# A change to a kernel

A Trainium2 kernel in raw Bass. Each change is traced through the code before it is run; then its result is given, and at the end why.

## The inputs

The reference program's inputs, by name, type and shape:

~~~text
r_x: float32 [1024, 2048]
ids: int32 [1024, 4]
tbl_0: float32 [1000000, 4]
tbl_1: float32 [10000, 4]
tbl_2: float32 [10000, 4]
tbl_3: float32 [100000, 4]
W_top1: float32 [2560, 512]
b_top1: float32 [512]
W_top2: float32 [512, 256]
b_top2: float32 [256]
W_top3: float32 [256, 1]
L0_rec_er_W1: float32 [2048, 2048]
L0_rec_er_b1: float32 [2048]
L0_rec_er_g1: float32 [2048]
L0_rec_er_be1: float32 [2048]
L0_rec_er_W2: float32 [2048, 2048]
L0_rec_er_b2: float32 [2048]
L0_rec_ei_W1: float32 [2048, 2048]
L0_rec_ei_b1: float32 [2048]
L0_rec_ei_g1: float32 [2048]
L0_rec_ei_be1: float32 [2048]
L0_rec_ei_W2: float32 [2048, 2048]
L0_rec_ei_b2: float32 [2048]
L0_rec_Wq_r: float32 [512, 512]
L0_rec_bq_r: float32 [512]
L0_rec_Wq_i: float32 [512, 512]
L0_rec_bq_i: float32 [512]
L0_rec_Wk_r: float32 [512, 512]
L0_rec_bk_r: float32 [512]
L0_rec_Wk_i: float32 [512, 512]
L0_rec_bk_i: float32 [512]
L0_rec_Wv_r: float32 [512, 512]
L0_rec_bv_r: float32 [512]
L0_rec_Wv_i: float32 [512, 512]
L0_rec_bv_i: float32 [512]
L0_rec_Wo_r: float32 [512, 512]
L0_rec_bo_r: float32 [512]
L0_rec_Wo_i: float32 [512, 512]
L0_rec_bo_i: float32 [512]
L0_rec_int_Wr: float32 [4, 512, 512]
L0_rec_int_Wi: float32 [4, 512, 512]
L0_rec_meas_Mr: float32 [512, 512]
L0_rec_meas_Mi: float32 [512, 512]
L0_rec_post_W: float32 [512, 512]
L0_rec_post_b: float32 [512]
L0_rec_post_g: float32 [512]
L0_rec_post_be: float32 [512]
~~~

## The kernel

This version passes the check below. Parts that the changes do not touch are left out, as marked.

~~~python
from contextlib import ExitStack
import concourse.bass as bass
import concourse.mybir as mybir
F32 = mybir.dt.float32
F32R = mybir.dt.float32r
BF16 = mybir.dt.bfloat16
U32 = mybir.dt.uint32
ACT = mybir.ActivationFunctionType
ALU = mybir.AluOpType
AX = mybir.AxisListType
P = 128
TOK = 1024
IN, HID, D, N, OUT = 2048, 2048, 512, 4, 512
H = 8
HD = D // H
# ... lines 16 to 18 left out
W = 512
TT = TOK // P
BT = 64
GB = P // N
KI = IN // P
KD = D // P
CHUNKS_A = 2 * HID // W + 1
MT = N * D // P
RAW = 4
SPL = 4
COL_B2 = 4 * KI
COL_BC = 4 * KI + 2 * MT
COL_PG = COL_BC + 8 * KD
COL_PBE = COL_PG + KD
COL_BVH = COL_PBE + KD
NCOL = COL_BVH + H
PC_ATT, PC_INT, PC_TOP = 0, 8 * KD, 8 * KD + 2 * N * KD
N_TOP = 2 * KD + KD + KD + KD // 2
NPIECE = PC_TOP + N_TOP
def split3(mm, out, ahi, alo, bhi, blo, first, last):
    mm(out, ahi, bhi, start=first, stop=False)
    mm(out, ahi, blo, start=False, stop=False)
    return mm(out, alo, bhi, start=False, stop=last)
class Stage:
    def __init__(self, nc, tag):
        self.nc, self.tag, self.ctx = nc, tag, ExitStack()
    def sb(self, name, shape, dt=F32):
        return self.ctx.enter_context(self.nc.sbuf_tensor(f"{self.tag}_{name}", shape, dt))
    def sem(self, name):
        return self.ctx.enter_context(self.nc.semaphore(f"{self.tag}_{name}"))
def phase_constants(nc, g):
    s = Stage(nc, "c")
    with s.ctx:
        zeroed = s.sem("zeroed")
        made = s.sem("made")
        cols_in = s.sem("cols_in")
        block = s.ctx.enter_context(nc.Block())
        @block.sync
        def _(sp):
            sp.dma_start(g.cols[:, :], g.cols_in).then_inc(cols_in, 16)
            sp.wait_ge(cols_in, 16)
        @block.gpsimd
        def _(pool):
            pool.memset(g.ident[:, :], 0.0).then_inc(zeroed, 1)
            pool.memset(g.mask[:, :, :], 0.0).then_inc(zeroed, 1)
            pool.memset(g.eps_ln[:, :], LN_EPS).then_inc(zeroed, 1)
            pool.memset(g.tiny[:, :], TINY).then_inc(zeroed, 1)
            pool.memset(g.tiny_hd[:, :], TINY / HD).then_inc(zeroed, 1)
            pool.memset(g.none[:, :], 0.0).then_inc(zeroed, 1)
            pool.wait_ge(zeroed, 6)
            pool.affine_select(out=g.ident[:, :], in_=g.ident[:, :], compare_op=ALU.not_equal, fill=1.0, base=0,
                               pattern=[[-1, P]], channel_multiplier=1).then_inc(made, 1)
            for q in range(N):
                pool.wait_ge(made, q + 1)
                pool.affine_select(out=g.mask[:, :, :], in_=g.mask[:, :, :], compare_op=ALU.not_equal, fill=1.0,
                                   base=-GB * q, pattern=[[0, N], [-1, GB]], channel_multiplier=1).then_inc(made, 1)
            pool.wait_ge(made, N + 1)
def phase_first_layers(nc, g):
    s = Stage(nc, "a")
    XRAW = 4
    with s.ctx:
        xraw = s.sb("xraw", [P, XRAW, TOK])
        xhi = s.sb("xhi", [P, KI, TOK], F32R)
        xlo = s.sb("xlo", [P, KI, TOK], F32R)
        wraw = s.sb("wraw", [P, RAW, W])
        whi = s.sb("whi", [P, SPL, W], F32R)
        wlo = s.sb("wlo", [P, SPL, W], F32R)
        bias = s.sb("bias", [P, CHUNKS_A * W])
        hst = s.sb("hst", [P, TT, W])
        x_loaded = [s.sem(f"x_loaded{i}") for i in range(XRAW)]
        x_hi = s.sem("x_hi")
        x_split = s.sem("x_split")
        w_loaded = [s.sem(f"w_loaded{i}") for i in range(RAW)]
        w_hi = s.sem("w_hi")
        w_split = s.sem("w_split")
        w_used = s.sem("w_used")
        bank_full = s.sem("bank_full")
        bank_read = s.sem("bank_read")
        stats_done = s.sem("stats_done")
        bias_in = s.sem("bias_in")
        stored = [s.sem(f"stored{i}") for i in range(TT)]
        block = s.ctx.enter_context(nc.Block())
        @block.sync
        def _(sp):
            sp.dma_start(bias[:, :], g.row1.rearrange("c n -> (c n)").partition_broadcast(P)).then_inc(bias_in, 16)
            with sp.Fori(0, CHUNKS_A) as c:
                for k in range(KI):
                    sp.wait_ge(w_split, c * KI + (k + 1))
                    sp.dma_start(wraw[:, k % RAW, :], g.w_first[c, k]).then_inc(w_loaded[k % RAW], 16)
        @block.gpsimd
        def _(pool):
            for k in range(KI):
                if k >= XRAW:
                    pool.wait_ge(x_split, k - XRAW + 1)
                pool.dma_start(xraw[:, k % XRAW, :], g.x_t[k]).then_inc(x_loaded[k % XRAW], 16)
            with pool.Fori(0, CHUNKS_A) as c:
                for t in range(TT):
                    pool.wait_ge(bank_read, c * TT + (TT + t + 1))
                    pool.dma_start(g.h_scr[c, t], hst[:, t, :]).then_inc(stored[t], 16)
# ... lines 118 to 121 left out
        def _(act):
# ... lines 123 to 134 left out
        def _(dve):
# ... lines 136 to 188 left out
def phase_second_layers(nc, g):
# ... lines 190 to 193 left out
    with s.ctx:
# ... lines 195 to 197 left out
        whi = s.sb("whi", [P, SPL, 2, 256], F32R)
        wlo = s.sb("wlo", [P, SPL, 2, 256], F32R)
# ... lines 200 to 210 left out
        w_loaded = [s.sem(f"w_loaded{i}") for i in range(RAW)]
        w_hi = s.sem("w_hi")
        w_split = s.sem("w_split")
        w_used = s.sem("w_used")
# ... lines 215 to 225 left out
        block = s.ctx.enter_context(nc.Block())
        acc = [g.ps[:, 4 + i, :] for i in range(4)]
        @block.sync
        def _(sp):
            with sp.Fori(0, 2 * CH) as c:
                for j in range(ST):
                    sp.wait_ge(w_split, c * ST + (j + 1))
                    sp.dma_start(wraw[:, j % RAW, :], g.w_second[c, j]).then_inc(w_loaded[j % RAW], 16)
        @block.gpsimd
        def _(pool):
            def load_h(br, j):
                pool.wait_ge(turned, br * KI + (2 * j + 2))
                src = g.h_scr[br * 4 + j // 2, :, :, (j % 2) * HW:(j % 2) * HW + HW]
                pool.dma_start(hl[:, j % 2, :, :], src.rearrange("t p f -> p t f")).then_inc(h_loaded[j % 2], 16)
            load_h(0, 0)
            load_h(0, 1)
            for br in range(2):
                for j in range(2, ST):
                    load_h(br, j)
                if br == 0:
                    load_h(1, 0)
                    load_h(1, 1)
                with pool.Fori(0, KD) as k:
                    for pair in range(2):
                        for half in range(2):
                            for h, t, done, sent in ((0, shi, s_hi, st_hi), (1, slo, s_split, st_lo)):
                                pool.wait_ge(done, br * (4 * CH) + k * 8 + (4 * pair + 2 * half + 2 + 4 * h))
                                dst = g.s_scr.rearrange(
                                        "e h c p k n b -> p e h c k (n b)")[
                                    :, br:br + 1, h, half * (W // GB):(half + 1) * (W // GB), bass.ds(k, 1),
                                    2 * pair * GB:2 * pair * GB + 2 * GB]
                                pool.dma_start(dst.rearrange("p e c k x -> p (e c k) x"),
                                               t[:, half, :, :, :].bitcast(F32).rearrange("p c n b -> p c (n b)")).then_inc(
# ... lines 259 to 263 left out
        def _(act):
# ... lines 265 to 269 left out
            def s_high(br, c):
                for b in range(4):
# ... lines 272 to 275 left out
                    act.activation(shi[:, b // 2, :, b % 2, :], acc[b].rearrange("p (g b) -> p g b", b=GB), ACT.Identity,
                                   bias=b2[:, b % 2:b % 2 + 1]).then_inc(s_hi, 1)
# ... lines 278 to 371 left out
        def _(pe):
            def turn(br, k):
                pe.wait_ge(h_normed, br * ST + (k // 2 + 1))
                pe.wait_ge(gelu_done, br * KI + (k + 1))
                for t in range(TT):
                    m = pe.transpose(g.ps[:, 2 * (k % 2) + t // 4, (t % 4) * P:(t % 4 + 1) * P],
                                     hl[:, (k // 2) % 2, t, (k % 2) * P:(k % 2 + 1) * P], g.ident[:, :])
                m.then_inc(turned, 1)
            def multiply(cc, j, br=None):
# ... lines 381 to 383 left out
                for b in range(4):
# ... lines 385 to 387 left out
                    for i in range(2):
                        k = 2 * j + i
                        cols = slice(half * W, half * W + W)
                        mm = split3(pe.matmul, acc[b], whi[:, j % SPL, i, m * P:(m + 1) * P],
# ... lines 392 to 419 left out
def phase_attention(nc, g):
    s = Stage(nc, "t")
    NB = TOK // BT
    C = N * BT
    NG = BT // GB
    GH = NG * 2
    NP = 8 * KD
    TR = 6
    M_Q, M_K, M_V, M_O = 0, 2, 4, 6
    with s.ctx:
        wraw = s.sb("wraw", [P, 2, W])
        whi = s.sb("whi", [P, NP, W], F32R)
        wlo = s.sb("wlo", [P, NP, W], F32R)
        sx = s.sb("sx", [P, 2, 2, NG, KD, P], F32R)
        qs = s.sb("qs", [P, 2, 2, C])
        ks = s.sb("ks", [P, 2, 2, 2, C])
        v = s.sb("v", [P, NG, H, 2, HD])
        sq = s.sb("sq", [P, 2, W])
# ... lines 438 to 444 stand in the diff
        ahi, alo = at[:, 0], at[:, 1]
        w_loaded = [s.sem(f"w_loaded{i}") for i in range(TR)]
        w_hi = s.sem("w_hi")
        w_split = s.sem("w_split")
        s_loaded = [s.sem(f"s_loaded{e}") for e in range(2)]
        projected = s.sem("projected")
        q_read = s.sem("q_read")
        k_read = s.sem("k_read")
        v_full = s.sem("v_full")
# ... lines 454 to 462 stand in the diff
        o_hi = s.sem("o_hi")
        o_split = s.sem("o_split")
        wo_full = s.sem("wo_full")
        a_hi = s.sem("a_hi")
# ... lines 467 to 473 stand in the diff
                return wraw[:, i, :]
            return at[:, (i - 2) // 2, (i - 2) % 2].rearrange("p e c -> p (e c)").bitcast(F32)
        def half(h):
            return slice(h * HD, (h + 1) * HD)
        def bcol(mat, m, rows=slice(0, P)):
            return g.cols[rows, COL_BC + mat * KD + m:COL_BC + mat * KD + m + 1]
        def by_group(ap):
            return ap.rearrange("p (g n b) -> p g n b", g=NG, n=N)
# ... lines 482 to 499 stand in the diff
                    for e in range(2):
                        for h, t in enumerate((ahi, alo)):
# ... lines 502 to 652 stand in the diff
            def a_low(b, m):
                dve.wait_ge(stored[m % 2], b * 128 + 64 * (m // 2 + 1))
                dve.wait_ge(a_hi, b * 8 + (2 * m + 2))
# ... lines 656 to 749 stand in the diff
            def project_out(b, alone=False):
                pe.wait_ge(w_split, NP)
# ... lines 752 to 758 stand in the diff
                        pe.wait_ge(a_split, b * 8 + (2 * m - 2))
# ... lines 760 to 796 stand in the diff
    NP = 2 * N * KD
    TR = 2 * N
    LEAST = 1e-34
    FLOOR = 2e-38
    HELPED = [(0, 1), (0, 2), (1, 2)]
    STEPS = N + 1 + 3 * 2 + 3 * 4 + 1
    with s.ctx:
        whi = s.sb("whi", [P, NP, W], F32R)
        wlo = s.sb("wlo", [P, NP, W], F32R)
# ... lines 806 to 808 left out
        mag = s.sb("mag", [P, N, W])
        inv = s.sb("inv", [P, N, W])
# ... lines 811 to 822 left out
        w_loaded = [s.sem(f"w_loaded{i}") for i in range(TR)]
        w_hi = s.sem("w_hi")
        w_split = s.sem("w_split")
# ... lines 826 to 832 left out
        squared = s.sem("squared")
        summed = s.sem("summed")
        mag_done = s.sem("mag_done")
        unit = s.sem("unit")
# ... lines 837 to 844 left out
        stored = s.sem("stored")
# ... lines 846 to 855 left out
            def store(t):
                sp.wait_ge(scaled, t + 1)
                sp.dma_start(g.sup_scr[bass.ds(t, 1)].rearrange("o p a n -> p (o a n)"),
                             sup[:, :, :].rearrange("p a n -> p (a n)")).then_inc(stored, 16)
# ... lines 860 to 899 left out
            def body(t, first):
                add_squares(t, 0)
                add_squares(t, 1)
                if not first:
                    fold(t - 1, 0)
                add_squares(t, 2)
                if not first:
                    fold(t - 1, 1)
                cosine(t, 0)
                add_squares(t, 3)
                cosine(t, 1)
                cosine(t, 2)
# ... lines 912 to 941 left out
            def magnitude(t, n):
                act.wait_ge(summed, t * N + (n + 1))
                act.activation(zero[:, n, :], mag[:, n, :], ACT.Relu, scale=-1.0 / LEAST, bias=k01[:, 1:2])
                act.activation(mag[:, n, :], mag[:, n, :], ACT.Sqrt, bias=k01[:, 0:1]).then_inc(mag_done, 1)
# ... lines 946 to 1002 left out
                def link(ins):
                    ins.then_inc(chain, 1)
                    done[0] += 1
                    dve.wait_ge(chain, t * STEPS + done[0])
# ... lines 1007 to 1091 left out
def phase_top(nc, g):
    s = Stage(nc, "e")
    R = 256
    NB, NT = TOK // R, R // P
    NP, TR = N_TOP, 8
# ... lines 1097 to 1099 left out
        whi = s.sb("whi", [P, NP, W], F32R)
        wlo = s.sb("wlo", [P, NP, W], F32R)
# ... lines 1102 to 1109 left out
        ahi = s.sb("ahi", [P, KD, R], F32R)
        alo = s.sb("alo", [P, KD, R], F32R)
# ... lines 1112 to 1127 left out
        w_loaded = [s.sem(f"w_loaded{i}") for i in range(TR)]
        row_in, w_hi, w_split = s.sem("row_in"), s.sem("w_hi"), s.sem("w_split")
# ... lines 1130 to 1137 left out
        a_hi, a_split = s.sem("a_hi"), s.sem("a_split")
# ... lines 1139 to 1166 left out
            def body(t):
                sp.wait_ge(s_turned, t * 4)
                sp.dma_start(sup[:, :, :, :, :].rearrange("p t a k n -> p t (a k n)"),
                             g.sup_scr[bass.ds(t * NT, NT)].rearrange("t p a n -> p t (a n)")).then_inc(sup_in, 16)
                sp.wait_ge(r_turned, t * 2)
                sp.dma_start(tx[:, :, :], g.h_scr[CHUNKS_A - 1, bass.ds(t * NT, NT)].rearrange(
                    "t p n -> p t n")).then_inc(tx_in, 16)
# ... lines 1174 to 1235 left out
            def pieces(i0, i1):
                for i in range(i0, i1):
                    act.wait_ge(w_loaded[i % TR], 16 * (i // TR + 1))
                    act.activation(whi[:, i, :], wraw[:, i % TR, :], ACT.Copy).then_inc(w_hi, 1)
            def body(t1, t2):
                if t1 is not None:
                    sup_high(t1)
                if t2 is None:
                    pieces(0, NP)
                if t2 is not None:
                    deviation(t2)
                if t1 is not None:
                    amplitude(t1, 0)
                    amplitude(t1, 1)
                if t2 is not None:
                    gelu(t2)
                if t1 is not None:
                    amplitude(t1, 2)
                    amplitude(t1, 3)
                if t2 is not None:
                    relu(t2)
# ... lines 1257 to 1313 left out
            def pieces(i0, i1):
                for i in range(i0, i1):
                    dve.wait_ge(w_hi, i + 1)
                    dve.tensor_tensor(wlo[:, i, :], wraw[:, i % TR, :], whi[:, i, :].bitcast(F32),
                                      ALU.subtract).then_inc(w_split, 1)
# ... lines 1319 to 1385 left out
            def turn(src, bank, done):
                for q in range(2):
                    for k in (2 * q, 2 * q + 1):
                        for i in range(NT):
                            mm = pe.transpose(g.ps[:, bank + q, (k % 2) * R + i * P:(k % 2) * R + (i + 1) * P],
                                              src[:, i, k * P:(k + 1) * P], g.ident[:, :])
                    mm.then_inc(done, 1)
# ... lines 1393 to 1412 left out
            def body(t1, t2):
                if t1 is not None:
                    turn_sup(t1)
                if t2 is not None:
                    post(t2)
                if t1 is not None:
                    measure(t1, 0)
                    measure(t1, 1)
                if t2 is not None:
                    turn_z(t2)
                if t1 is not None:
                    measure(t1, 2)
                if t2 is not None:
                    top_one(t2)
                if t1 is not None:
                    measure(t1, 3)
                if t2 is not None:
                    turn_r(t2)
                    top_two(t2)
            pipeline(pe, body)
def build(nc, g):
    with ExitStack() as ctx:
        g.ps = ctx.enter_context(nc.psum_tensor("banks", [P, 8, W], F32))
        g.cols = ctx.enter_context(nc.sbuf_tensor("cols", [P, NCOL], F32))
        g.ident = ctx.enter_context(nc.sbuf_tensor("ident", [P, P], F32))
        g.mask = ctx.enter_context(nc.sbuf_tensor("mask", [P, N, GB], F32))
# ... lines 1439 to 1441 left out
        g.tiny_hd = ctx.enter_context(nc.sbuf_tensor("tiny_hd", [P, 1], F32))
        phase_constants(nc, g)
        with nc.sbuf_tensor("stats", [P, CHUNKS_A * TT, 6], F32) as g.stats:
# ... lines 1445 to 1457 left out
    first = [e(b + "_W1").T.reshape(KI, P, 4, W)[:, :, c] for b in ("er", "ei") for c in range(4)]
# ... lines 1459 to 1471 left out
    pieces = []
# ... lines 1473 to 1487 left out
def program(nc, arrays):
    def tensor(name):
        v = arrays[name]
        return nc.dram_tensor(name, v.shape, mybir.dt.from_np(v.dtype), kind="ExternalInput").ap()
    g = Tensors()
    g.x_t, g.w_first, g.row1 = tensor("x_t"), tensor("w_first"), tensor("row1")
    g.w_second, g.cols_in = tensor("w_second"), tensor("cols_in")
# ... lines 1495 to 1498 left out
    g.s_scr = nc.dram_tensor("s_scr", (2, 2, TOK // GB, P, KD, N, GB), F32, kind="Internal").ap()
    g.a_scr = nc.dram_tensor("a_scr", (TOK // BT, N, P, 4, KD, BT), F32, kind="Internal").ap()
# ... lines 1501 to 1511 left out
~~~

## The check

Each version is built for the chip and then run in the instruction-level simulator with its race detector on. The run must end, and the outputs must be finite and agree with the reference within bounds. A version can fail by a data race, a semaphore race, a deadlock, NaN or inf, wrong values, a read of memory that it has not written, or a refusal by the build. The simulator fills memory that was never written with NaN and refuses most reads of bytes that still belong to an earlier tile. The race detector takes semaphore waits and drains, with what follows from them, as order. Queue order serves between TensorE's matmuls and transposes, except in the row-tile case below; on another engine it does not order a compute instruction's write after an earlier compute instruction's read, whatever the distance. It also counts as data races, when nothing orders them, two engines on one PSUM bank and 32-partition quadrant, reads included; two matmuls from different row tiles of one tiling mode into one bank and quadrant; and two Pool instructions in which different Q7 cores both read or both write the same 16 partitions, the cores being counted from each operand's start partition. A wait on an engine's compute instruction covers its earlier compute instructions. Most reads of SBUF or PSUM bytes last written under another tensor's name are refused, padding included.

## Change 1, to the kernel above

~~~diff
--- before.py
+++ after.py
@@ -438,7 +438,13 @@
         m2 = s.sb("m2", [P, W])
         pd = s.sb("pd", [P, GH, N, GB])
         ptl = s.sb("ptl", [P, 2, W])
-        sc = s.sb("sc", [P, 7, GH, N])
+        mg2 = s.sb("mg2", [P, KD, GH, N])
+        mag = s.sb("mag", [P, KD, GH, N])
+        top = s.sb("top", [P, KD, GH])
+        dif = s.sb("dif", [P, KD, GH, N])
+        ex = s.sb("ex", [P, KD, GH, N])
+        tot = s.sb("tot", [P, KD, GH])
+        inv = s.sb("inv", [P, KD, GH])
         ohi = s.sb("ohi", [P, KD, 2, C], F32R)
         olo = s.sb("olo", [P, KD, 2, C], F32R)
         at = s.sb("at", [P, 2, 2, 2, C], F32R)
@@ -454,9 +460,16 @@
         v_read = s.sem("v_read")
         scored = s.sem("scored")
         squared = s.sem("squared")
-        step = s.sem("step")
+        summed = s.sem("summed")
+        masked = s.sem("masked")
+        picked = s.sem("picked")
         mag_done = s.sem("mag_done")
+        top_done = s.sem("top_done")
+        dif_done = s.sem("dif_done")
         exp_done = s.sem("exp_done")
+        tot_done = s.sem("tot_done")
+        inv_done = s.sem("inv_done")
+        pd_made = s.sem("pd_made")
         p_turned = s.sem("p_turned")
         pt_read = s.sem("pt_read")
         mixed = s.sem("mixed")
@@ -467,7 +480,11 @@
         a_split = s.sem("a_split")
         stored = [s.sem(f"stored{i}") for i in range(2)]
         block = s.ctx.enter_context(nc.Block())
-        b_qk, b_sc, b_pt, b_mx = (g.ps[:, 2 * i:2 * i + 2, :] for i in range(4))
+        b_q = g.ps[:, 0, :]
+        b_k = g.ps[:, 1:3, :]
+        b_sc = g.ps[:, 3:5, :]
+        b_pm = g.ps[:, 5, :]
+        b_vo = g.ps[:, 6:8, :]
         def raw(i):
             i %= TR
             if i < 2:
@@ -482,18 +499,17 @@
         def by_state(ap):
             return ap.rearrange("p (n g b) -> p g n b", g=NG, n=N)
         def blocks(eng, body):
-            body(0, True, False)
-            with eng.Fori(1, NB - 1) as b:
-                body(b, False, False)
-            body(NB - 1, False, True)
+            body(0, True)
+            body(1, False)
+            with eng.Fori(2, NB) as b:
+                body(b, False)
         @block.sync
         def _(sp):
-            def load_s(b):
-                for e in range(2):
-                    for h in range(2):
-                        src = g.s_scr[e, h].rearrange("c p k n b -> p c (k n b)")[:, bass.ds(b * NG, NG), :]
-                        sp.dma_start(sx[:, e, h, :, :, :].bitcast(F32).rearrange("p g k c -> p g (k c)"),
-                                     src).then_inc(s_loaded[e], 16)
+            def load_s(b, e):
+                for h in range(2):
+                    src = g.s_scr[e, h].rearrange("c p k n b -> p c (k n b)")[:, bass.ds(b * NG, NG), :]
+                    sp.dma_start(sx[:, e, h, :, :, :].bitcast(F32).rearrange("p g k c -> p g (k c)"),
+                                 src).then_inc(s_loaded[e], 16)
             def store(b):
                 for m in range(KD):
                     sp.wait_ge(a_split, b * 8 + (2 * m + 2))
@@ -502,151 +518,178 @@
                             dst = g.a_scr.rearrange("b n p v k t -> b v k p n t")[bass.ds(b, 1), 2 * e + h, m]
                             sp.dma_start(dst.rearrange("o p n t -> p (o n) t"), t[:, m % 2, e, :].bitcast(F32).rearrange(
                                 "p (n t) -> p n t", n=N)).then_inc(stored[m % 2], 16)
-            def body(b, first, last):
-                if not first:
-                    store(b - 1)
-                if not last:
-                    sp.wait_ge(projected, b * 8 + 8)
-                    sp.wait_ge(v_full, b * 4 + 4)
-                    load_s(b + 1)
+            def reload(b):
+                sp.wait_ge(projected, b * 16 + 16)
+                for e in range(2):
+                    sp.wait_ge(v_full, b * 4 + (2 * e + 2))
+                    load_s(b + 1, e)
             for i in range(2):
                 sp.sem_inc(stored[i], 64)
-            load_s(0)
+            load_s(0, 0)
+            load_s(0, 1)
             for i in range(NP):
                 if i >= TR:
                     sp.wait_ge(w_split, i - TR + 1)
                 sp.dma_start(raw(i), g.w_pieces[PC_ATT + i]).then_inc(w_loaded[i % TR], 16)
-            blocks(sp, body)
+            reload(0)
+            reload(1)
+            store(0)
+            with sp.Fori(2, NB - 1) as b:
+                reload(b)
+                store(b - 1)
+            store(NB - 2)
             store(NB - 1)
             for i in range(2):
                 sp.wait_ge(stored[i], 64 * (2 * NB + 1))
         @block.scalar
         def _(act):
             def q_evac(b, m):
-                act.wait_ge(projected, b * 8 + (2 * m + 1))
                 if not isinstance(b, int) or 4 * b + m >= 2:
                     act.wait_ge(scored, b * 8 + (2 * m - 2))
                 for e in range(2):
+                    act.wait_ge(projected, b * 16 + (4 * m + e + 1))
                     for h in range(2):
-                        ins = act.activation(qs[half(e), m % 2, h, :], b_qk[half(h), 0, e * C:(e + 1) * C], ACT.Identity,
+                        ins = act.activation(qs[half(e), m % 2, h, :], b_q[half(h), e * C:(e + 1) * C], ACT.Identity,
                                              bias=bcol(M_Q + e, m, half(h)))
                     ins.then_inc(q_read, 1)
-            def square(b, m, h):
-                act.wait_ge(scored, b * 8 + (2 * m + h + 1))
-                act.wait_ge(step, b * 32 + 8 * m)
-                act.activation(sq[:, h, :], b_sc[:, h, :], ACT.Square).then_inc(squared, 1)
+            def square(b, m):
+                for h in range(2):
+                    act.wait_ge(scored, b * 8 + (2 * m + h + 1))
+                    if not isinstance(b, int) or 4 * b + m >= 1:
+                        act.wait_ge(summed, b * 4 + m)
+                    act.activation(sq[:, h, :], b_sc[:, h, :], ACT.Square).then_inc(squared, 1)
             def pt_evac(b, m):
                 act.wait_ge(p_turned, b * 4 + (m + 1))
                 if not isinstance(b, int) or 4 * b + m >= 2:
                     act.wait_ge(mixed, b * 4 + (m - 1))
-                act.activation(ptl[:, m % 2, :], b_pt[:, m % 2, :], ACT.Copy).then_inc(pt_read, 1)
+                act.activation(ptl[:, m % 2, :], b_pm, ACT.Copy).then_inc(pt_read, 1)
             def o_high(b, m):
                 act.wait_ge(mixed, b * 4 + (m + 1))
+                if not isinstance(b, int) or b >= 1:
+                    act.wait_ge(wo_full, b * 4)
                 for e in range(2):
                     for h in range(2):
                         x = COL_BVH + 2 * m + h
-                        ins = act.activation(ohi[half(h), m, e, :], b_mx[half(e), m % 2, h * C:(h + 1) * C], ACT.Identity,
+                        ins = act.activation(ohi[half(h), m, e, :], b_pm[half(e), h * C:(h + 1) * C], ACT.Identity,
                                              bias=g.cols[half(e), x:x + 1])
                     ins.then_inc(o_hi, 1)
+            def v_evac(b, i):
+                act.wait_ge(v_full, b * 4 + (i + 1))
+                if not isinstance(b, int) or b >= 1:
+                    act.wait_ge(mixed, b * 4)
+                act.activation(v[:, i % 2, :, i // 2, :], b_vo[:, i % 2, :].rearrange("p (h d) -> p h d", h=H),
+                               ACT.Copy).then_inc(v_read, 1)
+            def magnitude(b):
+                act.wait_ge(picked, b * 4 + 4)
+                if not isinstance(b, int) or b >= 1:
+                    act.wait_ge(dif_done, b)
+                act.activation(mag[:, :, :, :], mg2[:, :, :, :], ACT.Sqrt, scale=1.0 / HD,
+                               bias=g.tiny_hd[:, :]).then_inc(mag_done, 1)
+            def exponent(b):
+                act.wait_ge(dif_done, b + 1)
+                if not isinstance(b, int) or b >= 1:
+                    act.wait_ge(pd_made, b * 4)
+                act.activation(ex[:, :, :, :], dif[:, :, :, :], ACT.Exp).then_inc(exp_done, 1)
             def a_high(b, m):
                 act.wait_ge(wo_full, b * 4 + (m + 1))
                 act.wait_ge(stored[m % 2], b * 128 + 64 * (m // 2 + 1))
                 for e in range(2):
-                    act.activation(by_state(ahi[:, m % 2, e, :]), by_group(b_qk[:, m % 2, e * C:(e + 1) * C]), ACT.Identity,
+                    act.activation(by_state(ahi[:, m % 2, e, :]), by_group(b_vo[:, m % 2, e * C:(e + 1) * C]), ACT.Identity,
                                    bias=bcol(M_O + e, m)).then_inc(a_hi, 1)
-            def before(b, m):
-                return (b, m - 1) if m else (b - 1, KD - 1)
-            def body(b, first, last):
-                for m in range(KD):
-                    if m < KD - 1:
-                        q_evac(b, m + 1)
-                        if not (first and m == 0):
-                            pt_evac(*before(b, m))
-                    if first and m == 0:
-                        pieces(M_V * KD, M_O * KD)
-                    if first and m == 2:
-                        pieces(M_O * KD, NP)
-                    square(b, m, 0)
-                    square(b, m, 1)
-                    if m == KD - 1:
-                        if last:
-                            pt_evac(b, m - 1)
-                        else:
-                            q_evac(b + 1, 0)
-                            pt_evac(b, m - 1)
-                    act.wait_ge(step, b * 32 + (8 * m + 3))
-                    act.activation(sc[:, 1, :, :], sc[:, 0, :, :], ACT.Sqrt, scale=1.0 / HD,
-                                   bias=g.tiny_hd[:, :]).then_inc(mag_done, 1)
-                    act.wait_ge(step, b * 32 + (8 * m + 5))
-                    act.activation(sc[:, 4, :, :], sc[:, 3, :, :], ACT.Exp).then_inc(exp_done, 1)
-                    if not (first and m == 0):
-                        o_high(*before(b, m))
-                    if m == 0:
-                        for i in range(2 * NG):
-                            act.wait_ge(v_full, b * 4 + (i + 1))
-                            act.activation(v[:, i // 2, :, i % 2, :],
-                                           b_qk[:, i % 2, :].rearrange("p (h d) -> p h d", h=H),
-                                           ACT.Copy).then_inc(v_read, 1)
-                        if not first:
-                            for mm in range(KD):
-                                a_high(b - 1, mm)
             def pieces(i0, i1):
                 for i in range(i0, i1):
                     act.wait_ge(w_loaded[i % TR], 16 * (i // TR + 1))
                     act.activation(whi[:, i, :], raw(i), ACT.Copy).then_inc(w_hi, 1)
+            def body(b, first):
+                q_evac(b, 0)
+                for m in range(1, KD):
+                    q_evac(b, m)
+                    if not first:
+                        pt_evac(b - 1, m - 1)
+                    square(b, m - 1)
+                    if not first:
+                        o_high(b - 1, m - 1)
+                    if first and m == 1:
+                        pieces(M_V * KD, M_O * KD)
+                    if first and m == 3:
+                        pieces(M_O * KD, NP)
+                if not first:
+                    pt_evac(b - 1, KD - 1)
+                square(b, KD - 1)
+                if not first:
+                    o_high(b - 1, KD - 1)
+                v_evac(b, 0)
+                magnitude(b)
+                v_evac(b, 1)
+                exponent(b)
+                v_evac(b, 2)
+                v_evac(b, 3)
+                if not first:
+                    for m in range(KD):
+                        a_high(b - 1, m)
             pieces(0, M_V * KD)
-            q_evac(0, 0)
             blocks(act, body)
-            pt_evac(NB - 1, KD - 1)
-            o_high(NB - 1, KD - 1)
+            for m in range(KD):
+                pt_evac(NB - 1, m)
+                o_high(NB - 1, m)
             for m in range(KD):
                 a_high(NB - 1, m)
         @block.vector
         def _(dve):
             def k_evac(b, m):
-                dve.wait_ge(projected, b * 8 + (2 * m + 2))
                 if not isinstance(b, int) or 4 * b + m >= 2:
                     dve.wait_ge(scored, b * 8 + (2 * m - 2))
                 for e, part, at_half, sign in ((0, 0, 0, 1), (0, 1, 1, 1), (1, 0, 1, 1), (1, 1, 0, -1)):
+                    if part == 0:
+                        dve.wait_ge(projected, b * 16 + (4 * m + 2 + e + 1))
                     for h in range(2):
-                        ins = dve.tensor_scalar(ks[half(at_half), m % 2, h, part, :], b_qk[half(h), 1, e * C:(e + 1) * C],
+                        ins = dve.tensor_scalar(ks[half(at_half), m % 2, h, part, :], b_k[half(h), m % 2, e * C:(e + 1) * C],
                                                 bcol(M_K + e, m, half(h)), float(sign), ALU.add, ALU.mult)
                     ins.then_inc(k_read, 1)
-            def softmax(b, m, unit=None):
-                done = [0]
-                def link(ins):
-                    ins.then_inc(step, 1)
-                    done[0] += 1
-                    dve.wait_ge(step, b * 32 + (8 * m + done[0]))
+            def pick(b, m):
                 dve.wait_ge(squared, b * 8 + (2 * m + 2))
                 sqv = sq[:, :, :].rearrange("p h (a c) -> p a h c", a=2)
-                link(dve.tensor_tensor(m2[:, :].rearrange("p (h c) -> p h c", h=2), sqv[:, 0], sqv[:, 1], ALU.add))
+                dve.tensor_tensor(m2[:, :].rearrange("p (h c) -> p h c", h=2), sqv[:, 0], sqv[:, 1], ALU.add).then_inc(summed, 1)
                 sqv = m2[:, :].rearrange("p (g c) -> p g c", g=GH)
                 mask = g.mask[:, :, :].rearrange("p n b -> p (n b)").unsqueeze(1).to_broadcast([P, GH, P])
-                link(dve.tensor_tensor(sqv, sqv, mask, ALU.mult))
-                link(dve.tensor_reduce(sc[:, 0, :, :].rearrange("p g n -> p (g n)"),
-                                       m2[:, :].rearrange("p (x b) -> p x b", b=GB), AX.X, ALU.add))
-                if unit is not None:
-                    k_evac(*unit)
-                dve.wait_ge(mag_done, b * 4 + (m + 1))
-                link(dve.tensor_reduce(sc[:, 2, :, 0], sc[:, 1, :, :], AX.X, ALU.max))
-                link(dve.tensor_tensor(sc[:, 3, :, :], sc[:, 1, :, :],
-                                       sc[:, 2, :, 0:1].to_broadcast([P, GH, N]), ALU.subtract))
-                dve.wait_ge(exp_done, b * 4 + (m + 1))
-                link(dve.tensor_reduce(sc[:, 2, :, 1], sc[:, 4, :, :], AX.X, ALU.add))
-                link(dve.reciprocal(sc[:, 2, :, 2], sc[:, 2, :, 1]))
+                dve.wait_ge(summed, b * 4 + (m + 1))
+                dve.tensor_tensor(sqv, sqv, mask, ALU.mult).then_inc(masked, 1)
+                dve.wait_ge(masked, b * 4 + (m + 1))
+                if not isinstance(b, int) or b >= 1:
+                    dve.wait_ge(mag_done, b)
+                dve.tensor_reduce(mg2[:, m, :, :].rearrange("p g n -> p (g n)"),
+                                  m2[:, :].rearrange("p (x b) -> p x b", b=GB), AX.X, ALU.add).then_inc(picked, 1)
+            def shift(b):
+                dve.wait_ge(mag_done, b + 1)
+                dve.tensor_reduce(top[:, :, :].rearrange("p k g -> p (k g)"),
+                                  mag[:, :, :, :].rearrange("p k g n -> p (k g) n"), AX.X, ALU.max).then_inc(top_done, 1)
+                dve.wait_ge(top_done, b + 1)
+                dve.tensor_tensor(dif[:, :, :, :].rearrange("p k g n -> p (k g) n"),
+                                  mag[:, :, :, :].rearrange("p k g n -> p (k g) n"),
+                                  top[:, :, :].rearrange("p k g -> p (k g)").unsqueeze(2).to_broadcast([P, KD * GH, N]),
+                                  ALU.subtract).then_inc(dif_done, 1)
+            def total(b):
+                dve.wait_ge(exp_done, b + 1)
+                dve.tensor_reduce(tot[:, :, :].rearrange("p k g -> p (k g)"),
+                                  ex[:, :, :, :].rearrange("p k g n -> p (k g) n"), AX.X, ALU.add).then_inc(tot_done, 1)
+                dve.wait_ge(tot_done, b + 1)
+                dve.reciprocal(inv[:, :, :].rearrange("p k g -> p (k g)"),
+                               tot[:, :, :].rearrange("p k g -> p (k g)")).then_inc(inv_done, 1)
+            def spread(b, m):
+                dve.wait_ge(inv_done, b + 1)
+                if not isinstance(b, int) or 4 * b + m >= 1:
+                    dve.wait_ge(p_turned, b * 4 + m)
                 for x in range(GH):
-                    dve.wait_ge(p_turned, b * 4 + m) if x == 0 else None
                     ins = dve.scalar_tensor_tensor(
-                        out=pd[:, x, :, :], in0=sc[:, 4, x, :].unsqueeze(2).to_broadcast([P, N, GB]),
-                        scalar=sc[:, 2, x, 2:3], in1=g.mask[:, :, :], op0=ALU.mult, op1=ALU.mult)
-                ins.then_inc(step, 1)
+                        out=pd[:, x, :, :], in0=ex[:, m, x, :].unsqueeze(2).to_broadcast([P, N, GB]),
+                        scalar=inv[:, m, x:x + 1], in1=g.mask[:, :, :], op0=ALU.mult, op1=ALU.mult)
+                ins.then_inc(pd_made, 1)
             def o_low(b, m):
                 dve.wait_ge(o_hi, b * 8 + (2 * m + 2))
                 for e in range(2):
                     for h in range(2):
                         ins = dve.scalar_tensor_tensor(
-                            out=olo[half(h), m, e, :], in0=b_mx[half(e), m % 2, h * C:(h + 1) * C],
+                            out=olo[half(h), m, e, :], in0=b_pm[half(e), h * C:(h + 1) * C],
                             scalar=bcol(M_V + e, m, half(h)), in1=ohi[half(h), m, e, :].bitcast(F32),
                             op0=ALU.add, op1=ALU.subtract)
                     ins.then_inc(o_split, 1)
@@ -656,94 +699,102 @@
                 for e in range(2):
                     for gr in range(NG):
                         ins = dve.scalar_tensor_tensor(
-                            out=by_state(alo[:, m % 2, e, :])[:, gr], in0=by_group(b_qk[:, m % 2, e * C:(e + 1) * C])[:, gr],
+                            out=by_state(alo[:, m % 2, e, :])[:, gr], in0=by_group(b_vo[:, m % 2, e * C:(e + 1) * C])[:, gr],
                             scalar=bcol(M_O + e, m), in1=by_state(ahi[:, m % 2, e, :].bitcast(F32))[:, gr],
                             op0=ALU.add, op1=ALU.subtract)
                     ins.then_inc(a_split, 1)
-            def before(b, m):
-                return (b, m - 1) if m else (b - 1, KD - 1)
-            def body(b, first, last):
-                for m in range(KD):
-                    if m < KD - 1:
-                        k_evac(b, m + 1)
-                    if first and m == 0:
-                        pieces(M_V * KD, M_O * KD)
-                    if first and m == 2:
-                        pieces(M_O * KD, NP)
-                    softmax(b, m, (b + 1, 0) if m == KD - 1 and not last else None)
-                    if not (first and m == 0):
-                        o_low(*before(b, m))
-                    if m == 0 and not first:
-                        for mm in range(KD):
-                            a_low(b - 1, mm)
             def pieces(i0, i1):
                 for i in range(i0, i1):
                     dve.wait_ge(w_hi, i + 1)
                     dve.tensor_tensor(wlo[:, i, :], raw(i), whi[:, i, :].bitcast(F32),
                                       ALU.subtract).then_inc(w_split, 1)
+            def body(b, first):
+                k_evac(b, 0)
+                for m in range(1, KD):
+                    k_evac(b, m)
+                    pick(b, m - 1)
+                    if not first:
+                        spread(b - 1, m)
+                        o_low(b - 1, m - 1)
+                    if first and m == 1:
+                        pieces(M_V * KD, M_O * KD)
+                    if first and m == 3:
+                        pieces(M_O * KD, NP)
+                pick(b, KD - 1)
+                if not first:
+                    o_low(b - 1, KD - 1)
+                shift(b)
+                total(b)
+                spread(b, 0)
+                if not first:
+                    for m in range(KD):
+                        a_low(b - 1, m)
             pieces(0, M_V * KD)
-            k_evac(0, 0)
             blocks(dve, body)
-            o_low(NB - 1, KD - 1)
+            for m in range(KD):
+                if m < KD - 1:
+                    spread(NB - 1, m + 1)
+                o_low(NB - 1, m)
             for m in range(KD):
                 a_low(NB - 1, m)
         @block.tensor
         def _(pe):
-            def project(b, m, parts=(0, 1)):
-                for i in parts:
-                    pe.wait_ge(w_split, (M_Q, M_K)[i] * KD + 2 * KD)
-                    pe.wait_ge((q_read, k_read)[i], (b * 4 + m) * (2, 4)[i])
-                    if m == 2:
-                        pe.wait_ge(v_read, b * 4 + 4)
-                        if not (isinstance(b, int) and b == 0):
-                            pe.wait_ge(a_split, b * 8 - 2 + 2 * i)
-                    for e in range(2):
-                        pe.wait_ge(s_loaded[e], b * 32 + 32)
-                        for k in range(KD):
-                            w = ((M_Q, M_K)[i] + e) * KD + k
-                            mm = split3(pe.matmul, b_qk[:, i, e * C:(e + 1) * C], whi[:, w, m * P:(m + 1) * P],
-                                        wlo[:, w, m * P:(m + 1) * P], sx[:, e, 0, :, k, :], sx[:, e, 1, :, k, :],
-                                        k == 0, k == KD - 1)
+            def project(b, m, i):
+                pe.wait_ge(w_split, (M_Q, M_K)[i] * KD + 2 * KD)
+                if i == 0:
+                    if not isinstance(b, int) or 4 * b + m >= 1:
+                        pe.wait_ge(q_read, b * 8 + 2 * m)
+                elif not isinstance(b, int) or 4 * b + m >= 2:
+                    pe.wait_ge(k_read, b * 16 + (4 * m - 4))
+                out = b_q if i == 0 else b_k[:, m % 2, :]
+                for e in range(2):
+                    pe.wait_ge(s_loaded[e], b * 32 + 32)
+                    for k in range(KD):
+                        w = ((M_Q, M_K)[i] + e) * KD + k
+                        mm = split3(pe.matmul, out[:, e * C:(e + 1) * C], whi[:, w, m * P:(m + 1) * P],
+                                    wlo[:, w, m * P:(m + 1) * P], sx[:, e, 0, :, k, :], sx[:, e, 1, :, k, :],
+                                    k == 0, k == KD - 1)
                     mm.then_inc(projected, 1)
-            def values(b):
+            def values(b, i):
                 pe.wait_ge(w_split, M_O * KD)
-                for i in range(2 * NG):
-                    gr, e = i // 2, i % 2
-                    if i < 2:
-                        pe.wait_ge((q_read, k_read)[i], (b * 4 + 2) * (2, 4)[i])
-                    else:
-                        pe.wait_ge(v_read, b * 4 + (i - 1))
-                    for k in range(KD):
-                        w = (M_V + e) * KD + k
-                        mm = split3(pe.matmul, b_qk[:, i % 2, :], sx[:, e, 0, gr, k, :], sx[:, e, 1, gr, k, :],
-                                    whi[:, w, :], wlo[:, w, :], k == 0, k == KD - 1)
-                    mm.then_inc(v_full, 1)
-            def score(b, m, h):
-                if h == 0:
-                    pe.wait_ge(q_read, b * 8 + (2 * m + 2))
-                    pe.wait_ge(k_read, b * 16 + (4 * m + 4))
-                if not (isinstance(b, int) and b == 0 and m == 0):
-                    pe.wait_ge(squared, b * 8 + (2 * m - 1 + h))
-                for gr in range(NG):
-                    cols = slice(gr * P, (gr + 1) * P)
-                    out = b_sc[:, h, :].rearrange("p (a g c) -> p a g c", a=2, g=NG)[:, :, gr]
-                    mm = pe.matmul(out, qs[:, m % 2, h, cols], ks[:, m % 2, h, :, cols], start=True, stop=True)
-                mm.then_inc(scored, 1)
+                e, gr = i // 2, i % 2
+                if i >= 2:
+                    pe.wait_ge(v_read, b * 4 + (i - 1))
+                elif not isinstance(b, int) or b >= 2:
+                    pe.wait_ge(a_split, b * 8 - (10 - 2 * i))
+                elif b == 1:
+                    pe.wait_ge(v_read, 3 + i)
+                for k in range(KD):
+                    w = (M_V + e) * KD + k
+                    mm = split3(pe.matmul, b_vo[:, i % 2, :], sx[:, e, 0, gr, k, :], sx[:, e, 1, gr, k, :],
+                                whi[:, w, :], wlo[:, w, :], k == 0, k == KD - 1)
+                mm.then_inc(v_full, 1)
+            def score(b, m):
+                pe.wait_ge(q_read, b * 8 + (2 * m + 2))
+                pe.wait_ge(k_read, b * 16 + (4 * m + 4))
+                for h in range(2):
+                    if not isinstance(b, int) or 4 * b + m >= 1:
+                        pe.wait_ge(squared, b * 8 + (2 * m - 1 + h))
+                    for gr in range(NG):
+                        cols = slice(gr * P, (gr + 1) * P)
+                        out = b_sc[:, h, :].rearrange("p (a g c) -> p a g c", a=2, g=NG)[:, :, gr]
+                        mm = pe.matmul(out, qs[:, m % 2, h, cols], ks[:, m % 2, h, :, cols], start=True, stop=True)
+                    mm.then_inc(scored, 1)
             def turn(b, m):
-                pe.wait_ge(step, b * 32 + (8 * m + 8))
+                pe.wait_ge(pd_made, b * 4 + (m + 1))
+                if not isinstance(b, int) or 4 * b + m >= 1:
+                    pe.wait_ge(o_split, b * 8 + 2 * m)
                 for x in range(GH):
-                    mm = pe.transpose(b_pt[:, m % 2, x * P:(x + 1) * P],
+                    mm = pe.transpose(b_pm[:, x * P:(x + 1) * P],
                                       pd[:, x, :, :].rearrange("p n b -> p (n b)"), g.ident[:, :])
                 mm.then_inc(p_turned, 1)
             def mix(b, m):
                 pe.wait_ge(pt_read, b * 4 + (m + 1))
                 pe.wait_ge(v_read, b * 4 + 4)
-                if not isinstance(b, int) or 4 * b + m >= 2:
-                    pe.wait_ge(o_split, b * 8 + (2 * m - 2))
                 for h in range(2):
                     for gr in range(NG):
                         x = h * NG + gr
-                        mm = pe.matmul(b_mx[:, m % 2, x * P:(x + 1) * P],
+                        mm = pe.matmul(b_pm[:, x * P:(x + 1) * P],
                                        v[:, gr, 2 * m + h, :, :].rearrange("p e d -> p (e d)"),
                                        ptl[:, m % 2, x * P:(x + 1) * P], start=True, stop=True)
                 mm.then_inc(mixed, 1)
@@ -752,7 +803,7 @@
                 pe.wait_ge(o_split, b * 8 + 8)
                 for m in range(KD):
                     if m < 2 and alone:
-                        pe.wait_ge((q_read, k_read)[m], NB * 4 * (2, 4)[m])
+                        pe.wait_ge(a_split, b * 8 - (2 - 2 * m))
                     elif m < 2:
                         pe.wait_ge(v_read, b * 4 + (4 + 3 + m))
                     else:
@@ -760,37 +811,35 @@
                     for e in range(2):
                         for k in range(KD):
                             w = (M_O + e) * KD + k
-                            mm = split3(pe.matmul, b_qk[:, m % 2, e * C:(e + 1) * C], whi[:, w, m * P:(m + 1) * P],
+                            mm = split3(pe.matmul, b_vo[:, m % 2, e * C:(e + 1) * C], whi[:, w, m * P:(m + 1) * P],
                                         wlo[:, w, m * P:(m + 1) * P], ohi[:, k, e, :], olo[:, k, e, :],
                                         k == 0, k == KD - 1)
                     mm.then_inc(wo_full, 1)
-            def before(b, m):
-                return (b, m - 1) if m else (b - 1, KD - 1)
-            def body(b, first, last):
-                for m in range(KD - 1):
-                    project(b, m + 1)
-                    score(b, m, 0)
-                    if not (first and m == 0):
-                        turn(*before(b, m))
-                    score(b, m, 1)
-                    if not (first and m == 0):
-                        mix(*before(b, m))
-                    if m == 0:
-                        values(b)
-                        if not first:
-                            project_out(b - 1)
-                score(b, KD - 1, 0)
-                score(b, KD - 1, 1)
-                if not last:
-                    project(b + 1, 0, (0,))
-                turn(b, KD - 2)
-                if not last:
-                    project(b + 1, 0, (1,))
-                mix(b, KD - 2)
-            project(0, 0)
+            def body(b, first):
+                project(b, 0, 0)
+                project(b, 0, 1)
+                for m in range(1, KD):
+                    project(b, m, 0)
+                    if not first:
+                        turn(b - 1, m - 1)
+                    project(b, m, 1)
+                    score(b, m - 1)
+                    if not first:
+                        mix(b - 1, m - 1)
+                if not first:
+                    turn(b - 1, KD - 1)
+                values(b, 0)
+                score(b, KD - 1)
+                if not first:
+                    mix(b - 1, KD - 1)
+                for i in range(1, 4):
+                    values(b, i)
+                if not first:
+                    project_out(b - 1)
             blocks(pe, body)
-            turn(NB - 1, KD - 1)
-            mix(NB - 1, KD - 1)
+            for m in range(KD):
+                turn(NB - 1, m)
+                mix(NB - 1, m)
             project_out(NB - 1, True)
 def phase_interfere(nc, g):
     s = Stage(nc, "i")
~~~

### Trace

**Step 1. The diff in order.**
- Buffers: `sc` is replaced by `mg2`, `mag`, `top`, `dif`, `ex`, `tot`, `inv`.
- Semaphores: `step` is replaced by `summed`, `masked`, `picked`, `top_done`, `dif_done`, `tot_done`, `inv_done`, `pd_made`.
- PSUM: `b_q` is bank 0, `b_k` banks 1-2, `b_sc` 3-4, `b_pm` 5, `b_vo` 6-7.
- `blocks`: b=0 and b=1 are static, then `Fori(2, NB)` with NB=16.
- Sync queue: `load_s(b, e)`, `reload`, stores one block behind.
- ScalarE: `q_evac` waits per `e`; `square`, `pt_evac`, `o_high`, `v_evac`, `magnitude`, `exponent`, `a_high` are re-ordered.
- VectorE: `k_evac` waits per `e`; `softmax` becomes `pick`, `shift`, `total`, `spread`.
- - TensorE: `project` per matrix, with `projected` raised per `e`; `values(b, i)`, `turn`, `project_out` get new waits, `mix` loses its `o_split` wait, and these and `score` get a new order.

**Step 2. Space.** Bytes per partition in the phase: wraw 4096, whi and wlo 65536 each, sx 16384, qs 4096, ks 8192, v 8192, sq 4096, m2 2048, pd 2048, ptl 4096, ohi 8192, olo 8192, at 8192. The sum is 208896. The new small tensors are 256·4 + 64·3 = 1216, giving 210112. The globals cols 576, ident 512, mask 512 and a few small columns bring it to about 211.8 kB. The Trainium skill's SBUF page gives about 208 KiB usable. It fits by about 1 kB if `stats` (1728 bytes) is closed before this phase. The lines that would show this, 1445 to 1457, are left out, so no refusal can be claimed from print.

**Step 3. Count of `projected`.** `for e in range(2):` stands at 16 spaces in the new `project`, and `mm.then_inc(projected, 1)` at 20, so the increment is inside the `e` loop. One `project` gives 2, one (b, m) gives 4, one b gives 16. `q_evac` waits for `b * 16 + (4 * m + e + 1)`: for (0,0), 1 then 2. `k_evac` waits for `4 * m + 2 + e + 1`: 3 then 4. `reload(0)` waits for 16. The numbers agree with the increments.

**Step 4. What does the value 1 permit?** After `projected` = 1, ScalarE runs `act.activation(qs[half(0), 0, h, :], b_q[half(h), 0:256], ...)`. `b_q` is `g.ps[:, 0, :]`, one bank of 512 fp32. TensorE goes straight on with e=1: `out[:, e * C:(e + 1) * C]` is columns 256:512 of the same bank 0, on all 128 partitions, 4·3 = 12 matmuls. Is there a wait between e=0 and e=1 that would hold TensorE? The only one is `pe.wait_ge(s_loaded[e], b * 32 + 32)`, which a DMA raises. The `q_read` wait stands before the loop and is skipped at (0,0). Is ScalarE held until e=1 is written? Its wait for 2 comes only after the e=0 reads. So the e=0 reads of bank 0 and the e=1 writes of bank 0 have no order. The columns are disjoint, but the Trainium skill's PSUM page says to guard by bank and quadrant, not by address: disjoint columns of one bank collide too. All four quadrants are touched, `half(0)` and `half(1)` being read and all 128 partitions written.

**Step 5. Does another chain order them by accident?** For the middle trip (2,1): TensorE enters with `q_read` at 18, ScalarE waits for 37, then reads bank 0 columns 0:256. TensorE's next e=1 matmuls need only `s_loaded[1]` = 96, reached long before. Value 38 is waited for only before the second half. The last trip (15,3) is the same, with 253 and 254. On the first trip `pieces(0, M_V * KD)` on ScalarE may delay the read in time, but it makes no wait for the second half.

**Step 6. The K side.** `if part == 0: dve.wait_ge(projected, b * 16 + (4 * m + 2 + e + 1))`. VectorE reads `b_k[half(h), m % 2, 0:256]` after 3, while TensorE writes columns 256:512 of the same bank (1 for m=0). Alternating banks separates m from m+1, not the two halves of one m. The same fault stands here.

**Step 7. Bank 5.** `turn` waits for `o_split` `b * 8 + 2 * m`, all of m-1. `pt_evac` waits for `p_turned`, `mix` for `pt_read`, `o_high` for `mixed`, and `o_low` for both `o_hi` increments. Each engine hands the whole bank on, so this chain is sound.

**Step 8. Banks 6 and 7.** `values(b, 0)` for b≥2 waits for `b * 8 - 10`. For b=2 that is 6, reached by `a_low(0, 2)`, the last user of bank 6. With i=1 it is 8, reached by `a_low(0, 3)`. `values(b, 2)` waits for `v_read` `b * 4 + 1`. `project_out(b - 1)` waits for `b * 4 + 3 + m`. With `alone`, 118 and 120 match `a_low(14, 2)` and `a_low(14, 3)`, and `mix(15, 0)` has already waited for `v_read` 64. These banks are ordered.

**Step 9. Softmax chain.** `mg2` is written by `picked` 4b+1 to 4b+4, and `magnitude` waits for 4b+4. `shift` waits for `mag_done` b+1, `exponent` for `dif_done`, `total` for `exp_done`, and `spread` for `inv_done`. Reuse is guarded: `mg2` by `mag_done` b, `ex` by `pd_made` 4b, `pd` by `p_turned`. Every new tensor is written whole before its first read.

**Step 10. Progress.** In body 0, `project(0, 1, 0)` needs `q_read` 2 from `q_evac(0, 0)`, which needs `projected` 2. `values(0, 0)` needs `w_split` 24, supplied by `pieces` at m=1. In sync, `reload(1)` precedes `store(0)`, so body 2 gets its `sx` before block 0's store is waited for. `load_s(b + 1, e)` waits for `v_full` `4b + 2e + 2`, which matches `e, gr = i // 2, i % 2`. No cycle shows.

**Step 11. Weighing.** The half-bank reads of Steps 4 and 6 lack an order on every trip, starting at (0,0). The space question is open only on unseen lines and the printed tensors fit. Forecast: the race detector is expected to report ScalarE reading bank 0 against TensorE writing the e=1 half of that bank, or the like on banks 1-2 with VectorE.

Verdict before the run: it fails with a data race (chance of passing: 4 in 100).

### Result

The version failed with a data race.

~~~text
PsumBankConflict: PSUM bank conflict (core 0): Activation READ(banks) and the earlier PE WRITE(banks) both use PSUM bank 0, partitions 0-31, and nothing orders them: the earlier instruction is PE instruction #6808 and engine Activation is only synchronized with PE instructions through #6796.
Prior Instruction I-5760 :  PE Matmult out=[dt.float32@banks_set+256:[[4096, 128], [1, 256]]] in=[dt.float32r@t_sx_set+2432:[[4096, 128], [512, 2], [1, 128]], dt.float32r@t_wlo_set+3584:[[16384, 128], [1, 128]]] start_tensor_calc=False stop_tensor_calc=True tile_size=(128, 128) tile_position=(0, 0)  update:S[t_projected]++1
Current Instruction I-4696 : ACT Activation wait:S[t_projected]>=1 out=[dt.float32@t_qs_set:[[1024, 64], [1, 256]]] in=[dt.float32@banks_set:[[4096, 64], [1, 256]], dt.float32@cols_set+96:[[144, 64], [1, 1]], 1, 0] func=ActivationFunctionType.Identity 
~~~

## Trying a fix

Step 4 found it: ScalarE passes `t_projected` >= 1 (PE #6796), while PE #6808, twelve matmuls on, ends the e=1 half at `banks_set+256`, bank 0. Step 6's K reads need both halves too. Separately, `pick(0, 2)` rewrites `m2` without awaiting `pick(0, 1)`'s reduce; `picked` supplies that.

~~~diff
--- before.py
+++ after.py
@@ -547,6 +547,6 @@
                 if not isinstance(b, int) or 4 * b + m >= 2:
                     act.wait_ge(scored, b * 8 + (2 * m - 2))
+                act.wait_ge(projected, b * 16 + (4 * m + 2))
                 for e in range(2):
-                    act.wait_ge(projected, b * 16 + (4 * m + e + 1))
                     for h in range(2):
                         ins = act.activation(qs[half(e), m % 2, h, :], b_q[half(h), e * C:(e + 1) * C], ACT.Identity,
@@ -640,7 +640,6 @@
                 if not isinstance(b, int) or 4 * b + m >= 2:
                     dve.wait_ge(scored, b * 8 + (2 * m - 2))
+                dve.wait_ge(projected, b * 16 + (4 * m + 4))
                 for e, part, at_half, sign in ((0, 0, 0, 1), (0, 1, 1, 1), (1, 0, 1, 1), (1, 1, 0, -1)):
-                    if part == 0:
-                        dve.wait_ge(projected, b * 16 + (4 * m + 2 + e + 1))
                     for h in range(2):
                         ins = dve.tensor_scalar(ks[half(at_half), m % 2, h, part, :], b_k[half(h), m % 2, e * C:(e + 1) * C],
@@ -648,4 +647,5 @@
                     ins.then_inc(k_read, 1)
             def pick(b, m):
+                dve.wait_ge(picked, b * 4 + m)
                 dve.wait_ge(squared, b * 8 + (2 * m + 2))
                 sqv = sq[:, :, :].rearrange("p h (a c) -> p a h c", a=2)
~~~

Counts 4m+2 and 4m+4 cover every matmul of the Q or K bank, and TensorE returns to that bank only after `q_read` or `k_read`, so both directions are ordered. TensorE raises both halves without needing an evacuation between them, so no cycle arises. The `picked` wait asks only for earlier VectorE reduces. Space is unchanged. The remaining risk is another missing order inside the new softmax or on unseen lines; the other printed reuses have a chain of waits. Chance of passing: 88 in 100.

The patched version stopped with an error in the simulator.

~~~text
RuntimeError: Attempt to wait on semaphore #126 e_y_step but uncleared and last updated by a_stored6
~~~

### A second try, on top of the first

The first fault is gone: the run got past the bank conflict, and another fault that it hid shows. `e_y_step` waits on semaphore #126, last updated by `a_stored6` and never cleared. `Stage.sem` clears nothing, and no printed line does. The change takes eight names, `summed` through `pd_made`, for one `step`: 37 semaphores in `phase_attention` instead of 30. Likely the allocator hands out fresh numbers until they run out, then released ones, and the seven extra push the last phase onto one used by the first. A repair must return seven if it clears none. Seven VectorE counters rise in fixed order, 16 a block, so one `step` carries them: three per `pick`, then 13 to 16. Sqrt and Exp alternate on ScalarE, so `mag_done` carries both. `pd_made` stays, since block 0's body has fewer spreads. That makes 30 again.

~~~diff
--- before.py
+++ after.py
@@ -461,13 +461,6 @@
         scored = s.sem("scored")
         squared = s.sem("squared")
-        summed = s.sem("summed")
-        masked = s.sem("masked")
-        picked = s.sem("picked")
+        step = s.sem("step")
         mag_done = s.sem("mag_done")
-        top_done = s.sem("top_done")
-        dif_done = s.sem("dif_done")
-        exp_done = s.sem("exp_done")
-        tot_done = s.sem("tot_done")
-        inv_done = s.sem("inv_done")
         pd_made = s.sem("pd_made")
         p_turned = s.sem("p_turned")
@@ -557,5 +550,5 @@
                     act.wait_ge(scored, b * 8 + (2 * m + h + 1))
                     if not isinstance(b, int) or 4 * b + m >= 1:
-                        act.wait_ge(summed, b * 4 + m)
+                        act.wait_ge(step, b * 16 + (3 * m - 2))
                     act.activation(sq[:, h, :], b_sc[:, h, :], ACT.Square).then_inc(squared, 1)
             def pt_evac(b, m):
@@ -581,14 +574,12 @@
                                ACT.Copy).then_inc(v_read, 1)
             def magnitude(b):
-                act.wait_ge(picked, b * 4 + 4)
-                if not isinstance(b, int) or b >= 1:
-                    act.wait_ge(dif_done, b)
+                act.wait_ge(step, b * 16 + 12)
                 act.activation(mag[:, :, :, :], mg2[:, :, :, :], ACT.Sqrt, scale=1.0 / HD,
                                bias=g.tiny_hd[:, :]).then_inc(mag_done, 1)
             def exponent(b):
-                act.wait_ge(dif_done, b + 1)
+                act.wait_ge(step, b * 16 + 14)
                 if not isinstance(b, int) or b >= 1:
                     act.wait_ge(pd_made, b * 4)
-                act.activation(ex[:, :, :, :], dif[:, :, :, :], ACT.Exp).then_inc(exp_done, 1)
+                act.activation(ex[:, :, :, :], dif[:, :, :, :], ACT.Exp).then_inc(mag_done, 1)
             def a_high(b, m):
                 act.wait_ge(wo_full, b * 4 + (m + 1))
@@ -647,35 +638,35 @@
                     ins.then_inc(k_read, 1)
             def pick(b, m):
-                dve.wait_ge(picked, b * 4 + m)
+                dve.wait_ge(step, b * 16 + 3 * m)
                 dve.wait_ge(squared, b * 8 + (2 * m + 2))
                 sqv = sq[:, :, :].rearrange("p h (a c) -> p a h c", a=2)
-                dve.tensor_tensor(m2[:, :].rearrange("p (h c) -> p h c", h=2), sqv[:, 0], sqv[:, 1], ALU.add).then_inc(summed, 1)
+                dve.tensor_tensor(m2[:, :].rearrange("p (h c) -> p h c", h=2), sqv[:, 0], sqv[:, 1], ALU.add).then_inc(step, 1)
                 sqv = m2[:, :].rearrange("p (g c) -> p g c", g=GH)
                 mask = g.mask[:, :, :].rearrange("p n b -> p (n b)").unsqueeze(1).to_broadcast([P, GH, P])
-                dve.wait_ge(summed, b * 4 + (m + 1))
-                dve.tensor_tensor(sqv, sqv, mask, ALU.mult).then_inc(masked, 1)
-                dve.wait_ge(masked, b * 4 + (m + 1))
+                dve.wait_ge(step, b * 16 + (3 * m + 1))
+                dve.tensor_tensor(sqv, sqv, mask, ALU.mult).then_inc(step, 1)
+                dve.wait_ge(step, b * 16 + (3 * m + 2))
                 if not isinstance(b, int) or b >= 1:
-                    dve.wait_ge(mag_done, b)
+                    dve.wait_ge(mag_done, b * 2 - 1)
                 dve.tensor_reduce(mg2[:, m, :, :].rearrange("p g n -> p (g n)"),
-                                  m2[:, :].rearrange("p (x b) -> p x b", b=GB), AX.X, ALU.add).then_inc(picked, 1)
+                                  m2[:, :].rearrange("p (x b) -> p x b", b=GB), AX.X, ALU.add).then_inc(step, 1)
             def shift(b):
-                dve.wait_ge(mag_done, b + 1)
+                dve.wait_ge(mag_done, b * 2 + 1)
                 dve.tensor_reduce(top[:, :, :].rearrange("p k g -> p (k g)"),
-                                  mag[:, :, :, :].rearrange("p k g n -> p (k g) n"), AX.X, ALU.max).then_inc(top_done, 1)
-                dve.wait_ge(top_done, b + 1)
+                                  mag[:, :, :, :].rearrange("p k g n -> p (k g) n"), AX.X, ALU.max).then_inc(step, 1)
+                dve.wait_ge(step, b * 16 + 13)
                 dve.tensor_tensor(dif[:, :, :, :].rearrange("p k g n -> p (k g) n"),
                                   mag[:, :, :, :].rearrange("p k g n -> p (k g) n"),
                                   top[:, :, :].rearrange("p k g -> p (k g)").unsqueeze(2).to_broadcast([P, KD * GH, N]),
-                                  ALU.subtract).then_inc(dif_done, 1)
+                                  ALU.subtract).then_inc(step, 1)
             def total(b):
-                dve.wait_ge(exp_done, b + 1)
+                dve.wait_ge(mag_done, b * 2 + 2)
                 dve.tensor_reduce(tot[:, :, :].rearrange("p k g -> p (k g)"),
-                                  ex[:, :, :, :].rearrange("p k g n -> p (k g) n"), AX.X, ALU.add).then_inc(tot_done, 1)
-                dve.wait_ge(tot_done, b + 1)
+                                  ex[:, :, :, :].rearrange("p k g n -> p (k g) n"), AX.X, ALU.add).then_inc(step, 1)
+                dve.wait_ge(step, b * 16 + 15)
                 dve.reciprocal(inv[:, :, :].rearrange("p k g -> p (k g)"),
-                               tot[:, :, :].rearrange("p k g -> p (k g)")).then_inc(inv_done, 1)
+                               tot[:, :, :].rearrange("p k g -> p (k g)")).then_inc(step, 1)
             def spread(b, m):
-                dve.wait_ge(inv_done, b + 1)
+                dve.wait_ge(step, b * 16 + 16)
                 if not isinstance(b, int) or 4 * b + m >= 1:
                     dve.wait_ge(p_turned, b * 4 + m)
~~~

With 30 semaphores in the phase, as in the passing kernel, later phases should receive the numbers they had. The merged counts follow program order: `pick` ends at 3m+3, maxima, differences, sums and reciprocals are 13 to 16. `magnitude`'s wait for 16b+12 already covers the previous block's subtraction, so its reuse wait goes. At m=0 `square` waits for 16b-2, which needs only earlier work. The risk is that the allocation differs from this reading, or a miscount. Chance of passing: 87 in 100.

The patched version passed the check.

The pass confirms the whole-bank waits and the merged counters together. Neither the `m2` wait nor the merging was tested alone, and the patched version was not run on a chip. The patch cures the fault, but gives up evacuating one half while the other is projected. The allocator was a guess, and the lines that make and wait on `y_step` are left out. `e_y_step` is the name under which semaphore #126 is waited on, not the thing that waits. The second patch clears no semaphore: it lowers the number that this phase takes, and the message did not return. That a reused number was thereby avoided is inferred. "A repair must return seven" is unproven. Nor is "one used by the first" exact: tag `a` is `phase_first_layers`, after `phase_constants`.

## Why change 1 failed

The deciding rule is the Trainium skill's PSUM page: two engines are kept apart by bank and quadrant, and it measures such collisions raising errors and returning wrong data. On the chip the results would be at risk whenever the two accesses overlap in time. Before the change, one increment per matrix, raised after both halves, protected these reads.

The second fault's rule is in the simulator's message: a semaphore last updated under another name must be cleared before it is waited on. The kernel before the change, with one `step` in this phase, passed that check.

The trace in hindsight. The forecast was right about the first fault, and Steps 4 and 6 decide it. The message names only bank 0, not the K side.

Step 9 has an omission: its reuse list covers `mg2`, `ex` and `pd` but not `m2`. The change removed the `link` wait after the reduce that reads `m2`, and from `pick(0, 1)` to `pick(0, 2)` the chain through `squared` does not reach `picked`. In later blocks `p_turned`, through `pt_evac` and `squared`, and `mag_done` happen to order it. That makes a likely race on VectorE, never run alone.

Step 1 lists the new semaphores, but no step counts them, as Step 2 counts bytes. The second run stopped on a reused semaphore. Step 2 left space open on left-out lines; the build reached the simulator, so this version fits.

To carry over. When a completion count is split finer, to parts of one PSUM bank, check whether the producing engine still writes the rest of that bank and quadrant while the reader runs. When a chained wait is removed, list each scratch tile it kept from being overwritten. When one semaphore becomes many, count them over all phases, as bytes are counted.
